# A change to a kernel

A Trainium2 kernel in raw Bass. Each change is traced through the code before it is run; then its result is given, and at the end why.

## The inputs

From the reference program:

~~~python
kernel_name = 'mk_adaln_d1_jaxref_r8_c0fe92'
~~~

The reference program's inputs, by name, type and shape:

~~~text
L0_attn_hidden_states: float32 [1, 2048, 512]
L0_attn_W_in: float32 [2048, 512]
L0_attn_conv_w: float32 [1024, 4]
L0_attn_conv_b: float32 [1024]
L0_attn_Wx: float32 [64, 1024]
L0_attn_dt_ln_w: float32 [32]
L0_attn_b_ln_w: float32 [16]
L0_attn_c_ln_w: float32 [16]
L0_attn_Wdt: float32 [1024, 32]
L0_attn_dt_bias: float32 [1024]
L0_attn_A: float32 [1024, 16]
L0_attn_D_param: float32 [1024]
L0_attn_W_out: float32 [512, 1024]
L0_ffn_W: float32 [512, 512]
L0_ffn_b: float32 [512]
L0_ffn_A: float32 [512, 32]
L0_ffn_Bmat: float32 [32, 512]
L0_ffn_LiMEs: float32 [8, 32]
L0_c: float32 [1, 512]
L0_wmod: float32 [512, 3072]
~~~

## The kernel

This version passes the check below. Parts that the changes do not touch are left out, as marked.

~~~python
import concourse.bass as bass
from concourse import mybir
from contextlib import ExitStack
L, H, D, NS, R, K = 2048, 512, 1024, 16, 32, 4
E, RANK = 8, 32
P = 128
T = 256
NC = L // T
TT = T // P
DB = D // P
KT = H // P
HB = DB // 2
PAIRS = DB // 2
ITEMS = 2 * NS
BANKS = 2 * ITEMS
USES = 8
GROUP = 2
SLOT_LOADS = NS // GROUP // 2
XP = R + 2 * NS
class Chunk:
    def __init__(self, k, turn, par):
        self.k, self.turn, self.par = k, turn, par
        self.links = {}
    def first(self):
        return isinstance(self.k, int) and self.k == 0
    def later(self, n):
        return not isinstance(self.k, int) or self.k >= n
def static(k):
    return Chunk(k, k // 2, k % 2)
def build(nc, x, w_in, conv_w, conv_b, w_x, dt_w, b_w, c_w, w_dt, dt_bias, a_neg, d_par, w_out,
          ffn_w, ffn_b, ffn_a, bmat, limes, limes_t, cond, wmod, out):
    f32 = mybir.dt.float32
    ALU = mybir.AluOpType
    ACT = mybir.ActivationFunctionType
    AX = mybir.AxisListType.X
    with ExitStack() as ctx:
        def sb(name, *shape):
            return ctx.enter_context(nc.sbuf_tensor(name, list(shape), f32))
        def bank(name):
            return ctx.enter_context(nc.psum_tensor(name, [P, 512], f32))
        def sem(name):
            return ctx.enter_context(nc.semaphore(name))
# ... lines 43 to 54 left out
        an = sb("an", P, NS, DB)
# ... lines 56 to 65 left out
        ident = sb("ident", P, P)
# ... lines 67 to 84 left out
        cn = [sb(f"cn{i}", P, TT, NS) for i in range(2)]
        dt_t = sb("dt_t", R, T)
        b_t = sb("b_t", NS, T)
        delta = [sb(f"delta{i}", P, DB, T) for i in range(2)]
        du = [sb(f"du{i}", P, DB, T) for i in range(2)]
        brow = [sb(f"brow{i}", P, GROUP, T) for i in range(2)]
        drive = [sb(f"drive{i}", P, HB, T) for i in range(2)]
        st = [sb(f"st{i}", P, HB, T) for i in range(2)]
        carry = sb("carry", P, NS, DB)
        acc = [sb(f"acc{i}", P, TT, D) for i in range(2)]
        y = sb("y", P, DB, T)
# ... lines 96 to 102 left out
        bmv = sb("bmv", P, TT, 2)
        brs = sb("brs", P, TT, 2)
        zk = sb("zk", RANK, T)
        zall = sb("zall", RANK, L)
        hs = sb("hs", P, L // P, E)
        ds = sb("ds", P, L // P, E)
        lt = L // P
        tw = [st[0][:, 0:1, :].rearrange("p a t -> p (a t)")[:, i * lt * E:(i + 1) * lt * E]
              .rearrange("p (a b) -> p a b", b=E) for i in range(2)]
        tw += [st[0][:, 1:3, :].rearrange("p a t -> p (a t)")[:, i * lt * E:(i + 1) * lt * E]
               .rearrange("p (a b) -> p a b", b=E) for i in range(3)]
        tmx = sb("tmx", P, 2)
        tmr = sb("tmr", P, 2)
        tm = sb("tm", P, 4, lt)
        b_dram = nc.dram_tensor("b_rows", [2, NS, T], f32, kind="Internal").ap()
        base_dram = nc.dram_tensor("base", [L, H], f32, kind="Internal").ap()
        decay = [bank(f"decay{i}") for i in range(2)]
        stt = [bank(f"stt{i}") for i in range(2)]
        fp = [bank(f"fp{i}") for i in range(2)]
        bp = [bank(f"bp{i}") for i in range(2)]
        def nothing(c, p):
            pass
        def two(b):
            return (b if isinstance(b, bass.AP) else b[:, :]).rearrange("p (a t) -> p a t", a=2)
        w_loaded = [sem(f"w_loaded{i}") for i in range(4)]
        mod_loaded = sem("mod_loaded")
        const_made = sem("const_made")
# ... lines 130 to 158 left out
        decay_ready = sem("decay_ready")
        scan_done = sem("scan_done")
        drive_ready = sem("drive_ready")
        carry_saved = sem("carry_saved")
        st_turned = sem("st_turned")
        y_added = sem("y_added")
        r_full = [sem(f"r_full{i}") for i in range(2)]
        r_used = [sem(f"r_used{i}") for i in range(2)]
# ... lines 167 to 174 left out
        r_vlink = sem("r_vlink")
        r_alink = sem("r_alink")
        base_out = sem("base_out")
        t_link = sem("t_link")
        t_act = sem("t_act")
        t_pe = sem("t_pe")
        t_red = sem("t_red")
        base_in = sem("base_in")
        out_done = sem("out_done")
        GATE_USES = PAIRS // 2
        def before(c, use):
            last = isinstance(c.k, int) and c.k == NC - 1
            return USES * c.k + GATE_USES + use + (GATE_USES if use >= 3 and not last else 0)
        def before_gates(c, use):
            return use if c.first() else USES * c.k - 3 + use
        Y, ATTN, NORM, LIN, ADAPT = 0, 2, 3, 4, 5
        LEAST = -41.0
        F_VLINKS, F_ALINKS, F_GLINKS = 31, 14, 4
        R_VLINKS, R_ALINKS, G_ALINKS = 5, 1, 2 * PAIRS
        class Links:
            def __init__(self, eng, s, per):
                self.eng, self.s, self.per = eng, s, per
            def __call__(self, c, ins, wait=True):
                n = c.links[self.s.name] = c.links.get(self.s.name, 0) + 1
                ins.then_inc(self.s, 1)
                if wait:
                    self.eng.wait_ge(self.s, self.per * c.k + n)
            def close(self, c):
                assert c.links[self.s.name] == self.per, (self.s.name, c.links[self.s.name])
# ... lines 204 to 207 left out
        TAIL_W, TAIL_WT = 19, 5
        wt_all = [ub[0:E, 2 * q:2 * q + 2, :].rearrange("p a b -> p (a b)") for q in range(4)]
        block = ctx.enter_context(nc.Block())
        def over_chunks(eng, front, scan, back, gates):
            c0 = static(0)
            for p in range(ITEMS):
                front(c0, p)
            def chunk(c, prev, nxt):
                for p in range(ITEMS):
                    scan(c, p)
                    if prev is not None:
                        back(prev, p)
                    if nxt is not None:
                        front(nxt, p)
                    gates(c, p)
            chunk(c0, None, static(1))
            chunk(static(1), static(0), static(2))
            with eng.Fori(0, NC // 2 - 2) as m:
                c = [Chunk(2 * m + 1, m, 1), Chunk(2 * m + 2, m + 1, 0), Chunk(2 * m + 3, m + 1, 1),
                     Chunk(2 * m + 4, m + 2, 0)]
                chunk(c[1], c[0], c[2])
                chunk(c[2], c[1], c[3])
            chunk(static(NC - 2), static(NC - 3), static(NC - 1))
            last = static(NC - 1)
            chunk(last, static(NC - 2), None)
            return last
        @block.sync
        def _(sp):
            def load(dst, src, s):
                sp.dma_start(dst, src).then_inc(s, 16)
            def value(e):
                return e if isinstance(e, int) else sp.snap(e)
# ... lines 240 to 273 left out
            def scan(c, p):
                if p == 0:
                    rows(c, 0)
                    rows(c, 1)
                elif p % (2 * GROUP) == 0 and p + 2 * GROUP < ITEMS:
                    rows(c, p // (2 * GROUP) + 1)
            def rows(c, g):
                if g == 0:
                    sp.wait_ge(b_out, 16 * c.k + 16)
                if g >= 2 or c.later(1):
                    sp.wait_ge(drive_ready, ITEMS * c.k + 2 * GROUP * (g - 1))
                load(brow[g % 2][:], b_dram[c.par, GROUP * g:GROUP * (g + 1), :][None].broadcast_to([P, GROUP, T]),
                     brow_in[g % 2])
            def back(c, p):
                if p == 0:
                    at = value(c.k * T)
                    if c.later(1):
                        sp.wait_ge(base_out, 16 * c.k)
                    else:
                        sp.wait_ge(folded, 3)
                    load(xr[:], x[0, bass.ds(at, T), :].rearrange("(t p) h -> p t h", p=P), xr_in)
                if p == 31:
                    at, done = value(c.k * T), value(before(c, LIN) + 1)
                    for s in r_used:
                        sp.wait_ge(s, done)
                    load(base_dram[bass.ds(at, T), :].rearrange("(t p) h -> p t h", p=P), xr[:], base_out)
            last = over_chunks(sp, front, scan, back, nothing)
            for p in range(ITEMS):
                back(last, p)
            sp.wait_ge(base_out, 16 * NC)
            sp.wait_ge(y_added, BANKS * NC)
            for q, b in enumerate(base_tiles):
                load(b, base_dram[q * 512:(q + 1) * 512, :].rearrange("(t p) h -> p t h", p=P), base_in)
            for q, b in enumerate(base_tiles):
                sp.wait_ge(out_ready, 4 * (q + 1))
                load(out[0, q * 512:(q + 1) * 512, :].rearrange("(t p) h -> p t h", p=P), b, out_done)
            sp.wait_ge(out_done, 16 * len(base_tiles))
        @block.tensor
        def _(pe):
            def mm(o, a, b, start=True, stop=True):
                return nc.tensor.matmul(o, a, b, start=start, stop=stop)
# ... lines 315 to 331 left out
            def free(c, b, u):
                if u or c.later(1):
                    pe.wait_ge(f_used[b], USES * c.k + u)
            def rfree(b, uses):
                if not isinstance(uses, int) or uses:
                    pe.wait_ge(r_used[b], uses)
            def front(c, p):
# ... lines 339 to 387 left out
                if 26 <= p < 26 + PAIRS:
                    i = p - 26
                    b = i % 2
                    if i == 0:
                        pe.wait_ge(f_used[1], USES * c.k + 6)
                    free(c, b, 6 + i // 2)
                    for j in range(2):
                        last = mm(two(fp[b])[:, j, :], wdt[:, (2 * i + j) * P:(2 * i + j + 1) * P], dt_t[:])
                    last.then_inc(f_full[b], 1)
            def scan(c, p):
                item, h = ITEMS * c.k + p, p % 2
                pe.wait_ge(scan_done, 2 * item + 2)
                for tt in range(TT):
                    if p or c.later(1):
                        pe.wait_ge(y_added, 2 * item + tt - 1)
                    for j in range(HB):
                        last = nc.tensor.transpose(stt[tt][:, j * P:(j + 1) * P],
                                                   st[h][:, j, tt * P:(tt + 1) * P], ident[:])
                    last.then_inc(st_turned, 1)
            def back(c, p):
                if p < PAIRS:
                    i = p
                    if i == 0:
                        pe.wait_ge(y_added, BANKS * c.k + BANKS)
                    rfree(i % 2, before(c, Y + i // 2))
                    for j in range(2):
                        for tt in range(TT):
                            last = nc.tensor.transpose(
                                two(bp[i % 2])[:, j, tt * P:(tt + 1) * P],
                                acc[c.par][:, tt, (2 * i + j) * P:(2 * i + j + 1) * P], ident[:])
                    last.then_inc(r_full[i % 2], 1)
                if 6 <= p < 14:
                    if p == 6:
                        rfree(0, before(c, ATTN))
                        rfree(1, before(c, ATTN))
                        if c.first():
                            pe.wait_ge(folded, 3)
                    tt, part = divmod(p - 6, 4)
                    for i in (2 * part, 2 * part + 1):
                        last = mm(bp[tt][:, :], y[:, i, tt * P:(tt + 1) * P], wout[:, i, :], i == 0, i == DB - 1)
                    if part == 3:
                        last.then_inc(r_full[tt], 1)
                if p == 23:
                    pe.wait_ge(r_xn, c.k + 1)
                    for b in range(2):
                        rfree(b, before(c, NORM))
                        for j in range(2):
                            for tt in range(TT):
                                last = nc.tensor.transpose(
                                    two(bp[b])[:, j, tt * P:(tt + 1) * P],
                                    x2[1 - c.par][:, tt, (2 * b + j) * P:(2 * b + j + 1) * P], ident[:])
                        last.then_inc(r_full[b], 1)
                if 25 <= p < 29:
                    if p == 25:
                        rfree(0, before(c, LIN))
                        rfree(1, before(c, LIN))
                    tt, part = divmod(p - 25, 2)
                    for q in (2 * part, 2 * part + 1):
                        mm(bp[tt][:, :], h2t[c.par][:, q, tt * P:(tt + 1) * P], fw[:, q, :], q == 0, False)
                    if part:
                        mm(bp[tt][:, :], ones[0:1, :], fb[:], False, True).then_inc(r_full[tt], 1)
                if p == 29:
                    rfree(0, before(c, ADAPT))
                    for tt in range(TT):
                        for q in range(KT):
                            mm(bp[0][:, tt * E:(tt + 1) * E], h2t[c.par][:, q, tt * P:(tt + 1) * P], fw8[:, q, :], q == 0, False)
                        mm(bp[0][:, tt * E:(tt + 1) * E], ones[0:1, :], fb8[:], False, True)
                    for q in range(KT):
                        last = mm(bp[0][0:RANK, T:2 * T], fa[:, q, :], h2t[c.par][:, q, :], q == 0, q == KT - 1)
                    last.then_inc(r_full[0], 1)
                if p == 31:
                    rfree(0, before(c, ADAPT) + 1)
                    rfree(1, before(c, ADAPT))
                    for tt in range(TT):
                        last = mm(bp[1][:, tt * E:(tt + 1) * E], zk[:, tt * P:(tt + 1) * P], limt[:])
                    last.then_inc(r_full[1], 1)
            def gates(c, p):
                if 14 <= p < 14 + DB:
                    i, j = divmod(p - 14, 2)
                    if c.first() and p == 14:
                        pe.wait_ge(w_loaded[2], 16)
                    if j == 0:
                        rfree(i % 2, before_gates(c, i // 2))
                    for q in range(KT):
                        last = mm(two(bp[i % 2])[:, j, :], win[:, q, D + (2 * i + j) * P:D + (2 * i + j + 1) * P],
                                  ht_in[c.par][:, q, :], q == 0, q == KT - 1)
                    if j:
                        last.then_inc(r_full[i % 2], 1)
            last_c = over_chunks(pe, front, scan, back, gates)
            for p in range(ITEMS):
                back(last_c, p)
            pe.wait_ge(t_link, TAIL_W)
            pe.wait_ge(f_used[0], USES * NC)
            pe.wait_ge(f_used[1], USES * NC)
            banks = [fp[0], fp[1], decay[0], decay[1]]
            for q in range(4):
                for i in range(4):
                    last = nc.tensor.transpose(banks[q][0:E, i * P:(i + 1) * P], tw[0][:, 4 * q + i, :], ident[:])
# ... lines 486 to 489 left out
            for q in range(4):
                pe.wait_ge(t_act, TAIL_WT + q + 1)
                mm(pbanks[q][0:RANK, :], lim[:], wt_all[q]).then_inc(t_pe, 1)
            for i in range(L // P):
# ... lines 494 to 499 left out
        def _(act):
            A = nc.scalar.activation
# ... lines 502 to 512 left out
            def front(c, p):
# ... lines 514 to 552 left out
                if p == 25:
# ... lines 554 to 557 left out
                    A(dt_t[:], fp[1][0:R, 0:T], ACT.Copy)
                    A(b_t[:], fp[1][0:NS, T:2 * T], ACT.Copy).then_inc(f_used[1], 1)
                if 27 <= p < 27 + PAIRS:
                    i = p - 27
                    b = i % 2
                    dl, e = delta[c.par], du[c.par]
                    act.wait_ge(f_full[b], USES * k + 7 + i // 2)
                    if c.later(2):
                        act.wait_ge(decay_ready, BANKS * (k - 1))
                        act.wait_ge(drive_ready, ITEMS * (k - 1))
                    for j in range(2):
                        m = 2 * i + j
                        A(e[:, m, :], two(fp[b])[:, j, :], ACT.Abs, bias=dtb[:, m:m + 1])
                        last = A(dl[:, m, :], two(fp[b])[:, j, :], ACT.Relu, bias=dtb[:, m:m + 1])
                    last.then_inc(f_used[b], 1)
                    act.wait_ge(f_used[b], USES * k + 7 + i // 2)
                    s = slice(2 * i, 2 * i + 2)
                    flink(c, A(e[:, s, :], e[:, s, :], ACT.Exp, scale=-1.0))
                    A(e[:, s, :], e[:, s, :], ACT.Ln, bias=1.0).then_inc(f_ln, 1)
                if p == ITEMS - 1:
                    flink.close(c)
            def scan(c, p):
                n, h = divmod(p, 2)
                if n == 0:
                    act.wait_ge(f_du, PAIRS * c.k + 2 * h + 2)
                for b in range(2):
                    if p or c.later(1):
                        act.wait_ge(scan_done, BANKS * c.k + 2 * p + b - 1)
                    for j in range(2):
                        m = HB * h + 2 * b + j
                        last = A(two(decay[b])[:, j, :], delta[c.par][:, m, :], ACT.Exp,
                                 scale=an[:, n, m:m + 1])
                    last.then_inc(decay_ready, 1)
            def back(c, p):
                k = c.k
                if p == 16:
                    act.wait_ge(r_var, k + 1)
                    rlink(c, A(brs[:, :, 0], bmv[:, :, 1], ACT.Ln))
                    A(brs[:, :, 0], brs[:, :, 0], ACT.Exp, scale=-0.5).then_inc(r_rstd, 1)
                if p == 24:
                    for b in range(2):
                        act.wait_ge(r_full[b], before(c, NORM) + 1)
                        for j in range(2):
                            q = 2 * b + j
                            last = A(h2t[c.par][:, q, :], two(bp[b])[:, j, :], ACT.Identity,
                                     scale=mcol[:, 3, q:q + 1], bias=mcol[:, 2, q:q + 1])
                        last.then_inc(r_used[b], 1)
                if p == 30:
                    act.wait_ge(r_full[0], before(c, ADAPT) + 1)
                    if c.later(1):
                        act.wait_ge(r_full[1], before(c, Y))
                    A(hs[:, bass.ds(TT * k, TT), :], bp[0][:, 0:TT * E].rearrange("p (a b) -> p a b", a=TT), ACT.Copy)
                    A(zall[:, bass.ds(T * k, T)], bp[0][0:RANK, T:2 * T], ACT.Copy)
                    A(zk[:], bp[0][0:RANK, T:2 * T], ACT.Copy).then_inc(r_used[0], 1)
                if p == 31:
                    act.wait_ge(r_full[1], before(c, ADAPT) + 1)
                    A(ds[:, bass.ds(TT * k, TT), :], bp[1][:, 0:TT * E].rearrange("p (a b) -> p a b", a=TT),
                      ACT.Copy).then_inc(r_used[1], 1)
                    rlink.close(c)
            def gates(c, p):
                k = c.k
                if p in (16, 18, 20, 22):
                    i = (p - 16) // 2
                    s = slice(2 * i, 2 * i + 2)
                    act.wait_ge(r_full[i % 2], before_gates(c, i // 2) + 1)
                    A(y[:, s, :], two(bp[i % 2]), ACT.Copy).then_inc(r_used[i % 2], 1)
                if p in (19, 21, 23, 25):
                    i = (p - 19) // 2
                    act.wait_ge(g_cut, PAIRS * k + i + 1)
                    glink(c, A(ge[i % 2][:], ge[i % 2][:], ACT.Exp, scale=-1.0))
                    glink(c, A(ge[i % 2][:], ge[i % 2][:], ACT.Ln, bias=1.0))
                    A(ge[i % 2][:], ge[i % 2][:], ACT.Exp, scale=-1.0).then_inc(g_s, 1)
                if p == ITEMS - 1:
                    glink.close(c)
# ... lines 632 to 635 left out
            act.wait_ge(r_used[1], USES * NC)
            A(tw[0][:], hs[:], ACT.Abs, scale=odd[:]).then_inc(t_act, 1)
            A(tw[1][:], ds[:], ACT.Abs, scale=odd[:]).then_inc(t_act, 1)
            act.wait_ge(t_link, 8)
            A(tw[2][:], tw[2][:], ACT.Exp).then_inc(t_act, 1)
            act.wait_ge(t_link, 13)
            A(tw[3][:], tw[3][:], ACT.Exp, scale=-2.0).then_inc(t_act, 1)
            act.wait_ge(t_act, 4)
            A(tw[3][:], tw[3][:], ACT.Identity, bias=1.0).then_inc(t_act, 1)
            banks = [fp[0], fp[1], decay[0], decay[1]]
            for q in range(4):
                act.wait_ge(t_pe, q + 1)
                A(wt_all[q], banks[q][0:E, :], ACT.Copy).then_inc(t_act, 1)
        @block.gpsimd
        def _(gp):
            G = nc.gpsimd
            G.memset(ident[:], 0.0).then_inc(setup_link, 1)
            G.memset(ones[:], 1.0).then_inc(const_made, 1)
            gp.wait_ge(setup_link, 1)
            G.affine_select(out=ident[:], in_=ident[:], compare_op=ALU.not_equal, fill=1.0, base=0,
                            pattern=[[-1, P]], channel_multiplier=1).then_inc(const_made, 1)
            G.memset(upre[:, :, 0:K - 1], 0.0)
            G.memset(carry[:], 0.0).then_inc(const_made, 1)
            gp.wait_ge(const_made, 3)
            gp.wait_ge(w_loaded[0], w_all[0])
            for i in range(DB):
                G.tensor_scalar(diag_d[:, i, :], ident[:], dp[:, i:i + 1], 1.0, ALU.mult, ALU.mult)
            G.tensor_scalar(wdt[:], wdt[:], dtw[:], 1.0, ALU.mult, ALU.mult).then_inc(folded, 1)
            glink = Links(gp, f_glink, F_GLINKS)
            def fold():
                gp.wait_ge(w_loaded[3], w_all[3])
                gp.wait_ge(mod_made, 3)
                G.tensor_copy(fw8[:], fw[:, :, 0:E])
                G.tensor_copy(fb8[:], fb[:, 0:E]).then_inc(folded, 1)
                gp.wait_ge(folded, 2)
                G.tensor_tensor(wout[:], wout[:], gbc[:, 0:1, :].broadcast_to([P, DB, H]), ALU.mult)
                G.tensor_tensor(fw[:], fw[:], gbc[:, 1:2, :].broadcast_to([P, KT, H]), ALU.mult)
                G.tensor_tensor(fb[:], fb[:], gbc[0:1, 1, :], ALU.mult)
                G.tensor_tensor(bm[:], bm[:], gbc[0:RANK, 1, :], ALU.mult).then_inc(folded, 1)
            def front(c, p):
                if 28 <= p < 28 + PAIRS:
                    i = p - 28
                    s = slice(2 * i, 2 * i + 2)
                    gp.wait_ge(f_ln, PAIRS * c.k + i + 1)
                    glink(c, G.tensor_tensor(delta[c.par][:, s, :], delta[c.par][:, s, :], du[c.par][:, s, :], ALU.add))
                    G.tensor_tensor(du[c.par][:, s, :], delta[c.par][:, s, :], ub[:, s, :],
                                    ALU.mult).then_inc(f_du, 1)
                if p == ITEMS - 1:
                    glink.close(c)
            def scan(c, p):
                n, h = divmod(p, 2)
                item = ITEMS * c.k + p
                if n % GROUP == 0 and h == 0:
                    g = n // GROUP
                    gp.wait_ge(brow_in[g % 2], 16 * SLOT_LOADS * c.k + 16 * (g // 2) + 16)
                if n == 0:
                    gp.wait_ge(f_du, PAIRS * c.k + 2 * h + 2)
                if n or c.later(1):
                    gp.wait_ge(scan_done, 2 * item - 2)
                G.tensor_tensor(drive[h][:], du[c.par][:, HB * h:HB * (h + 1), :],
                                brow[(n // GROUP) % 2][:, n % GROUP:n % GROUP + 1, :].broadcast_to([P, HB, T]),
                                ALU.mult).then_inc(drive_ready, 1)
                if n or c.later(1):
                    m = n - 1 if n else NS - 1
                    G.tensor_copy(carry[:, m, HB * h:HB * (h + 1)], st[h][:, :, T - 1]).then_inc(carry_saved, 1)
                if c.first() and p == 4:
                    fold()
            last_c = over_chunks(gp, front, scan, nothing, nothing)
            gp.wait_ge(t_link, 2)
            G.partition_all_reduce(tmr[:], tmx[:], P, bass.bass_isa.ReduceOp.max).then_inc(t_red, 1)
        @block.vector
        def _(dve):
            V = nc.vector
            steps = [0]
            def link0(ins):
                steps[0] += 1
                ins.then_inc(setup_v, 1)
                dve.wait_ge(setup_v, steps[0])
# ... lines 714 to 808 left out
            def add_states(k, par, n, h):
                item = ITEMS * k + 2 * n + h
                for tt in range(TT):
                    dve.wait_ge(st_turned, 2 * item + tt + 1)
                    if n:
                        dve.wait_ge(y_added, 2 * item + tt - 3)
                    else:
                        dve.wait_ge(f_used[tt], USES * k + 4 + h)
                        dve.wait_ge(f_bc, k + 1)
                    o = acc[par][:, tt, h * 512:(h + 1) * 512]
                    V.scalar_tensor_tensor(o, stt[tt][:, :], cn[par][:, tt, n:n + 1], o, ALU.mult,
                                           ALU.add).then_inc(y_added, 1)
            def scan(c, p):
                n, h = divmod(p, 2)
                item = ITEMS * c.k + p
                dve.wait_ge(drive_ready, item + 1)
                if n or c.later(1):
                    dve.wait_ge(st_turned, 2 * item - 2)
                    dve.wait_ge(carry_saved, item - 1)
                elif h == 0:
                    dve.wait_ge(const_made, 3)
                for b in range(2):
                    dve.wait_ge(decay_ready, 2 * item + b + 1)
                    for j in range(2):
                        m = 2 * b + j
                        last = V.tensor_tensor_scan(st[h][:, m, :], two(decay[b])[:, j, :], drive[h][:, m, :],
                                                    carry[:, n, HB * h + m:HB * h + m + 1], ALU.mult, ALU.add)
                    last.then_inc(scan_done, 1)
                if p:
                    add_states(c.k, c.par, *divmod(p - 1, 2))
                elif c.later(1):
                    add_states(c.k - 1, 1 - c.par, NS - 1, 1)
            def back(c, p):
                k = c.k
                if 1 <= p < 1 + PAIRS:
                    i = p - 1
                    dve.wait_ge(r_full[i % 2], before(c, Y + i // 2) + 1)
                    dve.wait_ge(g_y, PAIRS * k + i + 1)
                    s = slice(2 * i, 2 * i + 2)
                    V.tensor_tensor(y[:, s, :], two(bp[i % 2]), y[:, s, :], ALU.mult).then_inc(r_used[i % 2], 1)
                if p in (11, 15):
                    tt = (p - 11) // 4
                    if tt == 0:
                        dve.wait_ge(xr_in, 16 * k + 16)
                    dve.wait_ge(r_full[tt], before(c, ATTN) + 1)
                    V.tensor_tensor(xr[:, tt, :], bp[tt][:, :], xr[:, tt, :], ALU.add).then_inc(r_used[tt], 1)
                    dve.wait_ge(r_used[tt], before(c, ATTN) + 1)
                    rlink(c, V.bn_stats(bst[:, tt, :], xr[:, tt, :]), tt == 1)
                    if tt:
                        V.memset(unused[:], 0.0)
                        for t2 in range(TT):
                            rlink(c, V.bn_aggr(bmv[:, t2, :], bst[:, t2, :]), t2 == TT - 1)
                        V.tensor_scalar(bmv[:, :, 1], bmv[:, :, 1], 1e-5, None, ALU.add).then_inc(r_var, 1)
                if p == 17:
                    dve.wait_ge(r_rstd, k + 1)
                    rlink(c, V.scalar_tensor_tensor(brs[:, :, 1], bmv[:, :, 0], -1.0, brs[:, :, 0], ALU.mult, ALU.mult))
                    for tt in range(TT):
                        last = V.tensor_scalar(x2[1 - c.par][:, tt, :], xr[:, tt, :], brs[:, tt, 0:1],
                                               brs[:, tt, 1:2], ALU.mult, ALU.add)
                    last.then_inc(r_xn, 1)
                if p in (28, 30):
                    tt = (p - 28) // 2
                    dve.wait_ge(r_full[tt], before(c, LIN) + 1)
                    V.tensor_tensor(xr[:, tt, :], bp[tt][:, :], xr[:, tt, :], ALU.add).then_inc(r_used[tt], 1)
                if p == ITEMS - 1:
                    rlink.close(c)
            def gates(c, p):
                if p in (17, 19, 21, 23):
                    i = (p - 17) // 2
                    s = slice(2 * i, 2 * i + 2)
                    dve.wait_ge(r_used[i % 2], before_gates(c, i // 2) + 1)
                    if i >= 2 or c.later(1):
                        dve.wait_ge(g_y, PAIRS * c.k + i - 1)
                    V.tensor_scalar(ge[i % 2][:], y[:, s, :], LEAST, None, ALU.max).then_inc(g_cut, 1)
                if p in (20, 22, 24, 26):
                    i = (p - 20) // 2
                    s = slice(2 * i, 2 * i + 2)
                    dve.wait_ge(g_s, PAIRS * c.k + i + 1)
                    V.tensor_tensor(y[:, s, :], y[:, s, :], ge[i % 2][:], ALU.mult).then_inc(g_y, 1)
            last_c = over_chunks(dve, front, scan, back, gates)
            add_states(NC - 1, 1, NS - 1, 1)
            for p in range(ITEMS):
                back(last_c, p)
            t = [0]
            def tl(ins):
                t[0] += 1
                ins.then_inc(t_link, 1)
                dve.wait_ge(t_link, t[0])
            def each(v):
                return v[:, :, None].broadcast_to([P, lt, E])
# ... lines 899 to 921 left out
            tl(V.reciprocal(tm[:, 2, :], tm[:, 2, :]))
            tl(V.tensor_tensor(tw[0][:], tw[2][:], each(tm[:, 2, :]), ALU.mult))
            assert t[0] == TAIL_W, t[0]
            pbanks = [bp[0], bp[1], stt[0], stt[1]]
            for q in range(4):
                dve.wait_ge(t_pe, 4 + q + 1)
                z = zall[:, q * 512:(q + 1) * 512].rearrange("p (a b) -> p a b", b=2)
                pm = pbanks[q][0:RANK, :].rearrange("p (a b) -> p a b", b=2)[:, :, 1:2].broadcast_to([RANK, 256, 2])
                V.scalar_tensor_tensor(z, z, 0.5, pm, ALU.mult, ALU.mult).then_inc(t_link, 1)
            dve.wait_ge(base_in, 16 * len(base_tiles))
            banks = [fp[0], fp[1], decay[0], decay[1]]
            for i in range(lt):
                dve.wait_ge(t_pe, 8 + i + 1)
                o = base_tiles[i // 4][:, i % 4, :]
                V.tensor_tensor(o, banks[i % 4][:, :], o, ALU.add).then_inc(out_ready, 1)
INS = ["x", "w_in", "conv_w", "conv_b", "w_x", "dt_w", "b_w", "c_w", "w_dt", "dt_bias", "a_neg", "d_par", "w_out",
       "ffn_w", "ffn_b", "ffn_a", "bmat", "limes", "limes_t", "cond", "wmod"]
def kernel(**inputs):
# ... lines 940 to 943 left out
    def tiles(a):
        return a.reshape(a.shape[0] // P, P, -1).transpose(1, 0, 2)
    def column(a):
        return a.reshape(-1, P).T
    at = "L0_attn_"
# ... lines 949 to 973 left out
    for name in INS:
        a = np.ascontiguousarray(data[name])
        arrays[name] = a
        args.append(nc.dram_tensor(name, a.shape, mybir.dt.from_np(a.dtype), kind="ExternalInput").ap())
    out = nc.dram_tensor("out", (1, L, H), mybir.dt.float32, kind="ExternalOutput").ap()
# ... lines 979 to 982 left out
~~~

## The check

Each version is built for the chip and then run in the instruction-level simulator with its race detector on. The run must end, and the outputs must be finite and agree with the reference within bounds. A version can fail by a data race, a semaphore race, a deadlock, NaN or inf, wrong values, a read of memory that it has not written, or a refusal by the build. The simulator fills memory that was never written with NaN and refuses most reads of bytes that still belong to an earlier tile.

## Change 1, to the kernel above

~~~diff
--- before.py
+++ after.py
@@ -13,6 +13,9 @@
 PAIRS = DB // 2
 ITEMS = 2 * NS
 BANKS = 2 * ITEMS
+RING = 4
+SAVE_LAG = 3
+ADD_LAG = 2
 USES = 8
 GROUP = 2
 SLOT_LOADS = NS // GROUP // 2
@@ -88,8 +91,8 @@
         delta = [sb(f"delta{i}", P, DB, T) for i in range(2)]
         du = [sb(f"du{i}", P, DB, T) for i in range(2)]
         brow = [sb(f"brow{i}", P, GROUP, T) for i in range(2)]
-        drive = [sb(f"drive{i}", P, HB, T) for i in range(2)]
-        st = [sb(f"st{i}", P, HB, T) for i in range(2)]
+        decay = [sb(f"decay{i}", P, HB, 1 + T) for i in range(2)]
+        st = [sb(f"st{i}", P, HB, 1 + T) for i in range(RING)]
         carry = sb("carry", P, NS, DB)
         acc = [sb(f"acc{i}", P, TT, D) for i in range(2)]
         y = sb("y", P, DB, T)
@@ -103,21 +106,19 @@
         bmv = sb("bmv", P, TT, 2)
         brs = sb("brs", P, TT, 2)
         zk = sb("zk", RANK, T)
-        zall = sb("zall", RANK, L)
         hs = sb("hs", P, L // P, E)
         ds = sb("ds", P, L // P, E)
         lt = L // P
-        tw = [st[0][:, 0:1, :].rearrange("p a t -> p (a t)")[:, i * lt * E:(i + 1) * lt * E]
-              .rearrange("p (a b) -> p a b", b=E) for i in range(2)]
-        tw += [st[0][:, 1:3, :].rearrange("p a t -> p (a t)")[:, i * lt * E:(i + 1) * lt * E]
-               .rearrange("p (a b) -> p a b", b=E) for i in range(3)]
+        tw = [st[0][:].rearrange("p a t -> p (a t)")[:, i * lt * E:(i + 1) * lt * E]
+              .rearrange("p (a b) -> p a b", b=E) for i in range(5)]
+        zall = y[0:RANK, :, :].rearrange("p a t -> p (a t)")
         tmx = sb("tmx", P, 2)
         tmr = sb("tmr", P, 2)
-        tm = sb("tm", P, 4, lt)
+        tm = st[1][:].rearrange("p a t -> p (a t)")[:, 0:3 * lt].rearrange("p (a b) -> p a b", b=lt)
         b_dram = nc.dram_tensor("b_rows", [2, NS, T], f32, kind="Internal").ap()
         base_dram = nc.dram_tensor("base", [L, H], f32, kind="Internal").ap()
-        decay = [bank(f"decay{i}") for i in range(2)]
-        stt = [bank(f"stt{i}") for i in range(2)]
+        z_dram = nc.dram_tensor("z", [RANK, L], f32, kind="Internal").ap()
+        stt = [bank(f"stt{i}") for i in range(2 * TT)]
         fp = [bank(f"fp{i}") for i in range(2)]
         bp = [bank(f"bp{i}") for i in range(2)]
         def nothing(c, p):
@@ -175,11 +176,13 @@
         r_vlink = sem("r_vlink")
         r_alink = sem("r_alink")
         base_out = sem("base_out")
+        z_out = sem("z_out")
         t_link = sem("t_link")
         t_act = sem("t_act")
         t_pe = sem("t_pe")
         t_red = sem("t_red")
         base_in = sem("base_in")
+        z_in = sem("z_in")
         out_done = sem("out_done")
         GATE_USES = PAIRS // 2
         def before(c, use):
@@ -293,13 +296,16 @@
                         sp.wait_ge(folded, 3)
                     load(xr[:], x[0, bass.ds(at, T), :].rearrange("(t p) h -> p t h", p=P), xr_in)
                 if p == 31:
-                    at, done = value(c.k * T), value(before(c, LIN) + 1)
-                    for s in r_used:
-                        sp.wait_ge(s, done)
+                    at, done = value(c.k * T), value(before(c, ADAPT) + 1)
+                    sp.wait_ge(r_full[1], done)
                     load(base_dram[bass.ds(at, T), :].rearrange("(t p) h -> p t h", p=P), xr[:], base_out)
+                    load(z_dram[:, bass.ds(at, T)], zk[:], z_out)
             last = over_chunks(sp, front, scan, back, nothing)
             for p in range(ITEMS):
                 back(last, p)
+            sp.wait_ge(z_out, 16 * NC)
+            sp.wait_ge(r_full[0], USES * NC)
+            load(zall, z_dram, z_in)
             sp.wait_ge(base_out, 16 * NC)
             sp.wait_ge(y_added, BANKS * NC)
             for q, b in enumerate(base_tiles):
@@ -396,17 +402,17 @@
                     last.then_inc(f_full[b], 1)
             def scan(c, p):
                 item, h = ITEMS * c.k + p, p % 2
-                pe.wait_ge(scan_done, 2 * item + 2)
+                pe.wait_ge(scan_done, item + 1)
                 for tt in range(TT):
-                    if p or c.later(1):
-                        pe.wait_ge(y_added, 2 * item + tt - 1)
+                    if p >= 2 or c.later(1):
+                        pe.wait_ge(y_added, 2 * item + tt - 3)
                     for j in range(HB):
-                        last = nc.tensor.transpose(stt[tt][:, j * P:(j + 1) * P],
-                                                   st[h][:, j, tt * P:(tt + 1) * P], ident[:])
+                        last = nc.tensor.transpose(stt[TT * h + tt][:, j * P:(j + 1) * P],
+                                                   st[p % RING][:, j, 1 + tt * P:1 + (tt + 1) * P], ident[:])
                     last.then_inc(st_turned, 1)
             def back(c, p):
-                if p < PAIRS:
-                    i = p
+                if 2 <= p < 2 + PAIRS:
+                    i = p - 2
                     if i == 0:
                         pe.wait_ge(y_added, BANKS * c.k + BANKS)
                     rfree(i % 2, before(c, Y + i // 2))
@@ -416,18 +422,18 @@
                                 two(bp[i % 2])[:, j, tt * P:(tt + 1) * P],
                                 acc[c.par][:, tt, (2 * i + j) * P:(2 * i + j + 1) * P], ident[:])
                     last.then_inc(r_full[i % 2], 1)
-                if 6 <= p < 14:
-                    if p == 6:
+                if 7 <= p < 15:
+                    if p == 7:
                         rfree(0, before(c, ATTN))
                         rfree(1, before(c, ATTN))
                         if c.first():
                             pe.wait_ge(folded, 3)
-                    tt, part = divmod(p - 6, 4)
+                    tt, part = divmod(p - 7, 4)
                     for i in (2 * part, 2 * part + 1):
                         last = mm(bp[tt][:, :], y[:, i, tt * P:(tt + 1) * P], wout[:, i, :], i == 0, i == DB - 1)
                     if part == 3:
                         last.then_inc(r_full[tt], 1)
-                if p == 23:
+                if p == 24:
                     pe.wait_ge(r_xn, c.k + 1)
                     for b in range(2):
                         rfree(b, before(c, NORM))
@@ -437,16 +443,16 @@
                                     two(bp[b])[:, j, tt * P:(tt + 1) * P],
                                     x2[1 - c.par][:, tt, (2 * b + j) * P:(2 * b + j + 1) * P], ident[:])
                         last.then_inc(r_full[b], 1)
-                if 25 <= p < 29:
-                    if p == 25:
+                if 26 <= p < 30:
+                    if p == 26:
                         rfree(0, before(c, LIN))
                         rfree(1, before(c, LIN))
-                    tt, part = divmod(p - 25, 2)
+                    tt, part = divmod(p - 26, 2)
                     for q in (2 * part, 2 * part + 1):
                         mm(bp[tt][:, :], h2t[c.par][:, q, tt * P:(tt + 1) * P], fw[:, q, :], q == 0, False)
                     if part:
                         mm(bp[tt][:, :], ones[0:1, :], fb[:], False, True).then_inc(r_full[tt], 1)
-                if p == 29:
+                if p == 30:
                     rfree(0, before(c, ADAPT))
                     for tt in range(TT):
                         for q in range(KT):
@@ -462,9 +468,9 @@
                         last = mm(bp[1][:, tt * E:(tt + 1) * E], zk[:, tt * P:(tt + 1) * P], limt[:])
                     last.then_inc(r_full[1], 1)
             def gates(c, p):
-                if 14 <= p < 14 + DB:
-                    i, j = divmod(p - 14, 2)
-                    if c.first() and p == 14:
+                if 15 <= p < 15 + DB:
+                    i, j = divmod(p - 15, 2)
+                    if c.first() and p == 15:
                         pe.wait_ge(w_loaded[2], 16)
                     if j == 0:
                         rfree(i % 2, before_gates(c, i // 2))
@@ -479,7 +485,7 @@
             pe.wait_ge(t_link, TAIL_W)
             pe.wait_ge(f_used[0], USES * NC)
             pe.wait_ge(f_used[1], USES * NC)
-            banks = [fp[0], fp[1], decay[0], decay[1]]
+            banks = [fp[0], fp[1], stt[2], stt[3]]
             for q in range(4):
                 for i in range(4):
                     last = nc.tensor.transpose(banks[q][0:E, i * P:(i + 1) * P], tw[0][:, 4 * q + i, :], ident[:])
@@ -563,7 +569,7 @@
                     dl, e = delta[c.par], du[c.par]
                     act.wait_ge(f_full[b], USES * k + 7 + i // 2)
                     if c.later(2):
-                        act.wait_ge(decay_ready, BANKS * (k - 1))
+                        act.wait_ge(decay_ready, ITEMS * (k - 1))
                         act.wait_ge(drive_ready, ITEMS * (k - 1))
                     for j in range(2):
                         m = 2 * i + j
@@ -578,23 +584,23 @@
                     flink.close(c)
             def scan(c, p):
                 n, h = divmod(p, 2)
+                if c.first() and n == 0:
+                    act.wait_ge(const_made, 3)
                 if n == 0:
                     act.wait_ge(f_du, PAIRS * c.k + 2 * h + 2)
-                for b in range(2):
-                    if p or c.later(1):
-                        act.wait_ge(scan_done, BANKS * c.k + 2 * p + b - 1)
-                    for j in range(2):
-                        m = HB * h + 2 * b + j
-                        last = A(two(decay[b])[:, j, :], delta[c.par][:, m, :], ACT.Exp,
-                                 scale=an[:, n, m:m + 1])
-                    last.then_inc(decay_ready, 1)
+                if p >= 2 or c.later(1):
+                    act.wait_ge(scan_done, ITEMS * c.k + p - 1)
+                for j in range(HB):
+                    m = HB * h + j
+                    last = A(decay[h][:, j, 1:], delta[c.par][:, m, :], ACT.Exp, scale=an[:, n, m:m + 1])
+                last.then_inc(decay_ready, 1)
             def back(c, p):
                 k = c.k
-                if p == 16:
+                if p == 17:
                     act.wait_ge(r_var, k + 1)
                     rlink(c, A(brs[:, :, 0], bmv[:, :, 1], ACT.Ln))
                     A(brs[:, :, 0], brs[:, :, 0], ACT.Exp, scale=-0.5).then_inc(r_rstd, 1)
-                if p == 24:
+                if p == 25:
                     for b in range(2):
                         act.wait_ge(r_full[b], before(c, NORM) + 1)
                         for j in range(2):
@@ -602,27 +608,26 @@
                             last = A(h2t[c.par][:, q, :], two(bp[b])[:, j, :], ACT.Identity,
                                      scale=mcol[:, 3, q:q + 1], bias=mcol[:, 2, q:q + 1])
                         last.then_inc(r_used[b], 1)
-                if p == 30:
+                if p == 31:
                     act.wait_ge(r_full[0], before(c, ADAPT) + 1)
                     if c.later(1):
                         act.wait_ge(r_full[1], before(c, Y))
+                        act.wait_ge(z_out, 16 * k)
                     A(hs[:, bass.ds(TT * k, TT), :], bp[0][:, 0:TT * E].rearrange("p (a b) -> p a b", a=TT), ACT.Copy)
-                    A(zall[:, bass.ds(T * k, T)], bp[0][0:RANK, T:2 * T], ACT.Copy)
                     A(zk[:], bp[0][0:RANK, T:2 * T], ACT.Copy).then_inc(r_used[0], 1)
-                if p == 31:
                     act.wait_ge(r_full[1], before(c, ADAPT) + 1)
                     A(ds[:, bass.ds(TT * k, TT), :], bp[1][:, 0:TT * E].rearrange("p (a b) -> p a b", a=TT),
                       ACT.Copy).then_inc(r_used[1], 1)
                     rlink.close(c)
             def gates(c, p):
                 k = c.k
-                if p in (16, 18, 20, 22):
-                    i = (p - 16) // 2
+                if p in (17, 19, 21, 23):
+                    i = (p - 17) // 2
                     s = slice(2 * i, 2 * i + 2)
                     act.wait_ge(r_full[i % 2], before_gates(c, i // 2) + 1)
                     A(y[:, s, :], two(bp[i % 2]), ACT.Copy).then_inc(r_used[i % 2], 1)
-                if p in (19, 21, 23, 25):
-                    i = (p - 19) // 2
+                if p in (20, 22, 24, 26):
+                    i = (p - 20) // 2
                     act.wait_ge(g_cut, PAIRS * k + i + 1)
                     glink(c, A(ge[i % 2][:], ge[i % 2][:], ACT.Exp, scale=-1.0))
                     glink(c, A(ge[i % 2][:], ge[i % 2][:], ACT.Ln, bias=1.0))
@@ -642,7 +647,7 @@
             A(tw[3][:], tw[3][:], ACT.Exp, scale=-2.0).then_inc(t_act, 1)
             act.wait_ge(t_act, 4)
             A(tw[3][:], tw[3][:], ACT.Identity, bias=1.0).then_inc(t_act, 1)
-            banks = [fp[0], fp[1], decay[0], decay[1]]
+            banks = [fp[0], fp[1], stt[2], stt[3]]
             for q in range(4):
                 act.wait_ge(t_pe, q + 1)
                 A(wt_all[q], banks[q][0:E, :], ACT.Copy).then_inc(t_act, 1)
@@ -655,6 +660,8 @@
             G.affine_select(out=ident[:], in_=ident[:], compare_op=ALU.not_equal, fill=1.0, base=0,
                             pattern=[[-1, P]], channel_multiplier=1).then_inc(const_made, 1)
             G.memset(upre[:, :, 0:K - 1], 0.0)
+            for b in decay:
+                G.memset(b[:, :, 0:1], 0.0)
             G.memset(carry[:], 0.0).then_inc(const_made, 1)
             gp.wait_ge(const_made, 3)
             gp.wait_ge(w_loaded[0], w_all[0])
@@ -690,14 +697,21 @@
                     gp.wait_ge(brow_in[g % 2], 16 * SLOT_LOADS * c.k + 16 * (g // 2) + 16)
                 if n == 0:
                     gp.wait_ge(f_du, PAIRS * c.k + 2 * h + 2)
-                if n or c.later(1):
-                    gp.wait_ge(scan_done, 2 * item - 2)
-                G.tensor_tensor(drive[h][:], du[c.par][:, HB * h:HB * (h + 1), :],
+                w = st[p % RING]
+                if p >= RING or c.later(1):
+                    gp.wait_ge(st_turned, 2 * item - 6)
+                if c.later(1):
+                    gp.wait_ge(carry_saved, item - ITEMS + 1)
+                if p >= SAVE_LAG or c.later(1):
+                    gp.wait_ge(scan_done, item - SAVE_LAG + 1)
+                G.tensor_tensor(w[:, :, 1:], du[c.par][:, HB * h:HB * (h + 1), :],
                                 brow[(n // GROUP) % 2][:, n % GROUP:n % GROUP + 1, :].broadcast_to([P, HB, T]),
-                                ALU.mult).then_inc(drive_ready, 1)
-                if n or c.later(1):
-                    m = n - 1 if n else NS - 1
-                    G.tensor_copy(carry[:, m, HB * h:HB * (h + 1)], st[h][:, :, T - 1]).then_inc(carry_saved, 1)
+                                ALU.mult)
+                G.tensor_copy(w[:, :, 0], carry[:, n, HB * h:HB * (h + 1)]).then_inc(drive_ready, 1)
+                if p >= SAVE_LAG or c.later(1):
+                    m, g = divmod((p - SAVE_LAG) % ITEMS, 2)
+                    G.tensor_copy(carry[:, m, HB * g:HB * (g + 1)],
+                                  st[(p - SAVE_LAG) % RING][:, :, T]).then_inc(carry_saved, 1)
                 if c.first() and p == 4:
                     fold()
             last_c = over_chunks(gp, front, scan, nothing, nothing)
@@ -816,38 +830,30 @@
                         dve.wait_ge(f_used[tt], USES * k + 4 + h)
                         dve.wait_ge(f_bc, k + 1)
                     o = acc[par][:, tt, h * 512:(h + 1) * 512]
-                    V.scalar_tensor_tensor(o, stt[tt][:, :], cn[par][:, tt, n:n + 1], o, ALU.mult,
+                    V.scalar_tensor_tensor(o, stt[TT * h + tt][:, :], cn[par][:, tt, n:n + 1], o, ALU.mult,
                                            ALU.add).then_inc(y_added, 1)
             def scan(c, p):
                 n, h = divmod(p, 2)
                 item = ITEMS * c.k + p
                 dve.wait_ge(drive_ready, item + 1)
-                if n or c.later(1):
-                    dve.wait_ge(st_turned, 2 * item - 2)
-                    dve.wait_ge(carry_saved, item - 1)
-                elif h == 0:
-                    dve.wait_ge(const_made, 3)
-                for b in range(2):
-                    dve.wait_ge(decay_ready, 2 * item + b + 1)
-                    for j in range(2):
-                        m = 2 * b + j
-                        last = V.tensor_tensor_scan(st[h][:, m, :], two(decay[b])[:, j, :], drive[h][:, m, :],
-                                                    carry[:, n, HB * h + m:HB * h + m + 1], ALU.mult, ALU.add)
-                    last.then_inc(scan_done, 1)
-                if p:
-                    add_states(c.k, c.par, *divmod(p - 1, 2))
+                dve.wait_ge(decay_ready, item + 1)
+                w = st[p % RING][:].rearrange("p a t -> p (a t)")
+                V.tensor_tensor_scan(w, decay[h][:].rearrange("p a t -> p (a t)"), w, 0.0, ALU.mult,
+                                     ALU.add).then_inc(scan_done, 1)
+                if p >= ADD_LAG:
+                    add_states(c.k, c.par, *divmod(p - ADD_LAG, 2))
                 elif c.later(1):
-                    add_states(c.k - 1, 1 - c.par, NS - 1, 1)
+                    add_states(c.k - 1, 1 - c.par, *divmod(p - ADD_LAG + ITEMS, 2))
             def back(c, p):
                 k = c.k
-                if 1 <= p < 1 + PAIRS:
-                    i = p - 1
+                if 3 <= p < 3 + PAIRS:
+                    i = p - 3
                     dve.wait_ge(r_full[i % 2], before(c, Y + i // 2) + 1)
                     dve.wait_ge(g_y, PAIRS * k + i + 1)
                     s = slice(2 * i, 2 * i + 2)
                     V.tensor_tensor(y[:, s, :], two(bp[i % 2]), y[:, s, :], ALU.mult).then_inc(r_used[i % 2], 1)
-                if p in (11, 15):
-                    tt = (p - 11) // 4
+                if p in (12, 16):
+                    tt = (p - 12) // 4
                     if tt == 0:
                         dve.wait_ge(xr_in, 16 * k + 16)
                     dve.wait_ge(r_full[tt], before(c, ATTN) + 1)
@@ -859,34 +865,35 @@
                         for t2 in range(TT):
                             rlink(c, V.bn_aggr(bmv[:, t2, :], bst[:, t2, :]), t2 == TT - 1)
                         V.tensor_scalar(bmv[:, :, 1], bmv[:, :, 1], 1e-5, None, ALU.add).then_inc(r_var, 1)
-                if p == 17:
+                if p == 18:
                     dve.wait_ge(r_rstd, k + 1)
                     rlink(c, V.scalar_tensor_tensor(brs[:, :, 1], bmv[:, :, 0], -1.0, brs[:, :, 0], ALU.mult, ALU.mult))
                     for tt in range(TT):
                         last = V.tensor_scalar(x2[1 - c.par][:, tt, :], xr[:, tt, :], brs[:, tt, 0:1],
                                                brs[:, tt, 1:2], ALU.mult, ALU.add)
                     last.then_inc(r_xn, 1)
-                if p in (28, 30):
-                    tt = (p - 28) // 2
+                if p in (29, 31):
+                    tt = (p - 29) // 2
                     dve.wait_ge(r_full[tt], before(c, LIN) + 1)
                     V.tensor_tensor(xr[:, tt, :], bp[tt][:, :], xr[:, tt, :], ALU.add).then_inc(r_used[tt], 1)
                 if p == ITEMS - 1:
                     rlink.close(c)
             def gates(c, p):
-                if p in (17, 19, 21, 23):
-                    i = (p - 17) // 2
+                if p in (18, 20, 22, 24):
+                    i = (p - 18) // 2
                     s = slice(2 * i, 2 * i + 2)
                     dve.wait_ge(r_used[i % 2], before_gates(c, i // 2) + 1)
                     if i >= 2 or c.later(1):
                         dve.wait_ge(g_y, PAIRS * c.k + i - 1)
                     V.tensor_scalar(ge[i % 2][:], y[:, s, :], LEAST, None, ALU.max).then_inc(g_cut, 1)
-                if p in (20, 22, 24, 26):
-                    i = (p - 20) // 2
+                if p in (21, 23, 25, 27):
+                    i = (p - 21) // 2
                     s = slice(2 * i, 2 * i + 2)
                     dve.wait_ge(g_s, PAIRS * c.k + i + 1)
                     V.tensor_tensor(y[:, s, :], y[:, s, :], ge[i % 2][:], ALU.mult).then_inc(g_y, 1)
             last_c = over_chunks(dve, front, scan, back, gates)
-            add_states(NC - 1, 1, NS - 1, 1)
+            for p in range(ITEMS - ADD_LAG, ITEMS):
+                add_states(NC - 1, 1, *divmod(p, 2))
             for p in range(ITEMS):
                 back(last_c, p)
             t = [0]
@@ -922,6 +929,7 @@
             tl(V.reciprocal(tm[:, 2, :], tm[:, 2, :]))
             tl(V.tensor_tensor(tw[0][:], tw[2][:], each(tm[:, 2, :]), ALU.mult))
             assert t[0] == TAIL_W, t[0]
+            dve.wait_ge(z_in, 16)
             pbanks = [bp[0], bp[1], stt[0], stt[1]]
             for q in range(4):
                 dve.wait_ge(t_pe, 4 + q + 1)
@@ -929,7 +937,7 @@
                 pm = pbanks[q][0:RANK, :].rearrange("p (a b) -> p a b", b=2)[:, :, 1:2].broadcast_to([RANK, 256, 2])
                 V.scalar_tensor_tensor(z, z, 0.5, pm, ALU.mult, ALU.mult).then_inc(t_link, 1)
             dve.wait_ge(base_in, 16 * len(base_tiles))
-            banks = [fp[0], fp[1], decay[0], decay[1]]
+            banks = [fp[0], fp[1], stt[2], stt[3]]
             for i in range(lt):
                 dve.wait_ge(t_pe, 8 + i + 1)
                 o = base_tiles[i // 4][:, i % 4, :]
~~~

### Trace

1. Hunks in order.
- Constants: `RING = 4`, `SAVE_LAG = 3`, `ADD_LAG = 2`.
- Buffers: `drive` goes; `decay` moves to SBUF, two of [P,4,257]; `st` becomes four of [P,4,257].
- Aliases: `tw` flat in `st[0]`, `tm` in `st[1]`, `zall` in `y`. New `z_dram`; `stt` has four banks.
- Semaphores: `z_out`, `z_in`.
- SP: `back` p 31 waits on `r_full[1]` and stores `zk`; the tail loads `zall`.
- PE: `scan` uses ring slots and four banks; `back` and `gates` move later; tail banks change.
- ACT: one `decay_ready` per item; `back` 30 merges into 31; gates shift by one.
- GpSimd: memsets of decay column 0, drive written into `st`, carry in and out.
- DVE: one flat scan, adds two items late, shifted `back` and `gates`, `z_in` wait.

2. Space. Removed: drive 8192, old st 8192, zall 8192, tm 256, in all 24832 bytes per partition. Added: 6 × 4112 = 24672. Even with each tensor padded to 4128 it is 24768, which is less. PSUM: stt 4 + fp 2 + bp 2 = 8 banks, the whole of it and no more.

3. Scan arithmetic. The flat row has 1028 elements. Element 0 of each 257-wide segment has decay 0 and value `carry`, so the state becomes 0·prev + carry. Elements 1 to 256 follow the recurrence, and `[:, :, T]` is the last state. Does anything read unwritten bytes? Decay column 0 comes from `G.memset(b[:, :, 0:1], 0.0)` ahead of the carry memset that raises `const_made` to 3; ACT waits for 3 and `decay_ready` carries that to DVE. `w[:, :, 1:]` and `w[:, :, 0]` fill each slot. Input and output share identical addresses, and both SBUF inputs start at partition 0, so the Trainium skill's different-quadrant hang on VectorE has no first party here.

4. Ring on item i. GpSimd writes slot i%4 after `st_turned` ≥ 2i−6, which is 2(i−4)+2: both transposes of item i−4 are over. Trip i=4: waits 2, item 0 turned. Item 32: waits 58, item 28. The save of item i−4 ran in GpSimd step i−1, directly before. Can the write pass that read? Both cover the same partitions, and by the Trainium skill's GPSIMD page core k starts N+1 only after its share of N, always on partitions 16k..16k+15; the stale-read warning concerns a different core's partitions. Closed.

5. Carry. The save in step i is item i−3, with `scan_done` ≥ i−2 and one increment per item, so that scan is over. p=3 saves item 0, m=0, g=0. Item 32 saves (0−3)%32=29, m=14, g=1, slot (−3)%4=1=29%4. A read at item i ≥ 32 waits `carry_saved` ≥ i−31, the count after item i−32 is saved; item 32 waits 1. In chunk 0 the memset and `gp.wait_ge(const_made, 3)` cover it.

6. The increment `drive_ready` sits on the second GpSimd instruction. Does it cover the tensor_tensor? All eight cores must finish the copy, and each finishes its tensor_tensor share first. DVE waits i+1. The removed DVE waits on `st_turned` and `carry_saved` guarded the st slot and carry; DVE no longer reads carry, and the slot's guard reaches it through `drive_ready`.

7. Decay buffers: ACT writes `decay[h]` for item i after `scan_done` ≥ i−1, the scan of i−2. Item 2 waits 1, item 255 waits 254. Delta reuse waits `decay_ready` ≥ 32(k−1), all of chunk k−2. Brow loads wait `drive_ready` 32k+4(g−1), the end of group g−2; the rate is unchanged.

8. PSUM of the states. PE item i uses `stt[2h+tt]` after `y_added` ≥ 2i+tt−3, exactly the add (i−2,tt), numbered 2(i−2)+tt+1. DVE reads the same bank after `st_turned` 2i+tt+1. Item 31: PE waits 59 and 60; DVE step 31 adds item 29, giving 60. DVE's own accumulate wait is 2i+tt−3 for n ≥ 1, satisfied by item i−2.

9. Chunk boundary. Items 30 and 31 of the previous chunk are added at DVE steps 0 and 1. PE `back` waits for 64(k+1) at p=2, so no wait points at a later DVE step. After the last chunk the loop over 30, 31 supplies them before `back`.

10. Order of bp uses. PE: Y 2..5, ATTN 7..14, gates 15..22, NORM 24, LIN 26..29, ADAPT 30 and 31, which matches `before` and `before_gates`. Cross waits: DVE Y 3..6 follows PE 2..5; PE 7 needs DVE 6; DVE 12 needs PE 10; DVE 16 needs PE 14; PE 17 needs DVE 16; ACT 17 needs DVE 16 and PE 16; DVE 18 needs ACT 17; PE 24 needs DVE 18 and ACT 23; ACT 25 needs PE 24; PE 26 needs ACT 25; DVE 29 needs PE 27; PE 30 needs DVE 29. Gates: ACT 20 needs DVE 18; DVE 21 needs ACT 20; DVE 22 needs `g_y` from 21. No cycle.

11. Step 31 could be circular: PE waits ACT's zk and DVE's LIN; ACT waits PE's last `r_full[1]`. ACT issues the zk copy with its increment before that second wait, and DVE 31 needs only PE 29. Closed.

12. SP 31 dropped the `r_used` waits. Is xr complete? PE passes `rfree(0, before(c, ADAPT) + 1)` and `rfree(1, before(c, ADAPT))` before incrementing `r_full[1]`; both LIN adds and zk lie behind it. For k=0 the value is 2+5+2+1=10; for k=7 it is 64. zk is rewritten after `z_out` ≥ 16k and `r_full[1]` ≥ 8k+2, the previous ADAPT use. Only one z store is in flight, so 16k cannot be met by a mix.

13. `zall` over `y`: the load waits `z_out` 128 and `r_full[0]` 64, after the last ATTN matmuls that read y. It holds 8·256=2048 columns on 32 partitions, equal to L. DVE waits `z_in` 16. Whether `base_tiles` overlaps y is in an omitted line.

14. Tail aliases. `tw` ends at 640 of 1028; `tm` needs 48. The last GpSimd save (step 255, item 252) reads `st[0]` at flat 256, 513, 770, 1027. ACT's early writes to tw[0] and tw[1] cover 0..255 and miss it. tw[2] and tw[4] include 256 and 513; GpSimd's `t_red` instruction follows the save, but the DVE lines that first write tw[2] are omitted. `st[1]` was last saved at step 252. Tail banks `stt[2]`, `stt[3]` are written after `TAIL_W`, past every add.

15. Weighing: every printed count agrees with the new lags. The riskiest new access is GpSimd's drive write into a ring slot, closed by `gp.wait_ge(st_turned, 2 * item - 6)` with the core-local order of the save. What remains open is the omitted tail and front lines. The forecast is a pass.

Verdict before the run: it passes the check (chance of passing: 80 in 100).

### Result

The version failed with a data race.

~~~text
RaceCondition: Single-core race (core 0)
WRITE(st0) without proper synchronization with prior op READ(st0) which is Pool instruction #38, but this WRITE is only synchronized with Pool instructions through #33.
Prior Instruction I-6890 :  PL TensorCopy out=[dt.float32@carry_set:[[128, 128], [1, 4]]] in=[dt.float32@st0_set+256:[[1028, 128], [257, 4]]]  update:S[carry_saved]++1
Current Instruction I-6894 :  PL TensorTensor wait:S[scan_done]>=2 out=[dt.float32@st0_set+1:[[1028, 128], [257, 4], [1, 256]]] in=[dt.float32@du0_set:[[2048, 128], [1, 1024]], dt.float32@brow1_set:[[512, 128], [0, 4], [1, 256]]] op=AluOpType.mult 
~~~

## Trying a fix

The current instruction is GpSimd's drive multiply of item 4: it waits for `scan_done` 2 and writes `st[0]` from column 1. The prior one, #38, is step 3's save of item 0, which reads column 256 (`[:, :, T]`). Three GpSimd instructions make step 3, #36 to #38, and two make step 1, #32 and #33, so `scan_done` 2 proves only #33, the `drive_ready` increment of item 1. `st_turned` 2 proves no more. The ring write that the change added therefore relies on queue order, which step 4 called closed. A repair must await item i-4's save, which makes `carry_saved` i-3. That count also covers the old `item - ITEMS + 1`. DVE's tail reuse of `st[0]` has the same gap: `drive_ready` precedes the last save.

~~~diff
--- before.py
+++ after.py
@@ -701,6 +701,5 @@
                 if p >= RING or c.later(1):
                     gp.wait_ge(st_turned, 2 * item - 6)
-                if c.later(1):
-                    gp.wait_ge(carry_saved, item - ITEMS + 1)
+                    gp.wait_ge(carry_saved, item - RING + 1)
                 if p >= SAVE_LAG or c.later(1):
                     gp.wait_ge(scan_done, item - SAVE_LAG + 1)
@@ -898,4 +897,5 @@
                 back(last_c, p)
             t = [0]
+            dve.wait_ge(carry_saved, ITEMS * NC - SAVE_LAG)
             def tl(ins):
                 t[0] += 1
~~~

Item 4 waits for 1, item 5 for 2 and item 32 for 29. Each count is reached by the preceding step, so the write follows the save and no wait points ahead. GpSimd makes 256 - 3 = 253 saves, exactly what DVE awaits in the tail, and they need nothing from that tail. No space is added. The remaining risk is a second race or wrong order in the omitted front and tail lines, whose neighbours moved. Chance of passing: 77 in 100.

The patched version passed the check.

The run confirms that awaiting the save cures the reported race; a chip run was not made. `carry_saved` adds real order and gives up any overlap of a save with the next drive multiply. The DVE tail wait was not tested alone and may be more order than needed. "has the same gap" guessed at left-out lines: GpSimd raises `t_red` after the last save, and an omitted DVE wait on it would close the gap.

## Why change 1 failed

The race detector asks here for a semaphore path from the last read of a slot to its overwrite, even though both run on the Pool queue. Before the change DVE overwrote `st` and held `dve.wait_ge(carry_saved, item - 1)`, the save of the slot's former item.

On a chip only the checker appears to object (not run): every operand of both instructions starts at partition 0, and the GPSIMD page says a core starts N+1 after finishing its share of N, so each partition's read and write fall to one core.

The trace in hindsight. The forecast failed at step 4. It named the right pair of accesses and closed it by core-local order. That argument speaks to the silicon. The check also includes a race detector, and the trace assumed that Pool queue order would satisfy it.

The printed code pointed the other way. The change removed DVE's `carry_saved` wait and moved the overwrite to GpSimd, whose only `carry_saved` wait was absent in chunk 0 and later asked only for the save of item i-32. The kernel also places waits between dependent Pool instructions, as in `gp.wait_ge(setup_link, 1)` before `affine_select` and `glink` between the delta add and the `du` multiply.

Step 6 listed the removed wait and said that the slot's guard reaches DVE through `drive_ready`, but that guard had no term for the save. Step 15 repeated the closing of step 4. Step 14 rightly left the tail's first write of `tw[2]` open; the patched version adds a wait there, and its pass does not show that the wait was needed.

To carry over. When a change moves the overwrite of a buffer onto the engine that also reads it last, check that a semaphore wait or an explicit drain covers that read's completion; this race detector did not accept Pool program order, even where the GPSIMD page's core-local order protects the same partitions.
